# A change to a kernel

A Trainium2 kernel in Tile for eight cores. Each change is traced through the code before it is run; then its result is given, and at the end why.

## The inputs

From the reference program:

~~~python
kernel_name = 'mk_conv_attn_hybrid_d2_conv_nchw1024_r4_29b6e8'
~~~

The reference program's inputs, by name, type and shape, before any split over the cores:

~~~text
x: bfloat16 [16, 256, 14, 14]
L0_conv_w1: bfloat16 [64, 256, 1, 1]
L0_conv_b1: bfloat16 [64]
L0_conv_g1: bfloat16 [64]
L0_conv_be1: bfloat16 [64]
L0_conv_w2: bfloat16 [64, 64, 3, 3]
L0_conv_b2: bfloat16 [64]
L0_conv_g2: bfloat16 [64]
L0_conv_be2: bfloat16 [64]
L0_conv_w3: bfloat16 [256, 64, 1, 1]
L0_conv_b3: bfloat16 [256]
L0_conv_g3: bfloat16 [256]
L0_conv_be3: bfloat16 [256]
L0_conv_residual_scale: bfloat16 [1]
L1_attn_w_qkv: bfloat16 [256, 768]
L1_attn_w_out: bfloat16 [256, 256]
L1_attn_b_out: bfloat16 [256]
L1_ffn_gate_w: bfloat16 [256, 8]
L1_ffn_gate_b: bfloat16 [8]
L1_ffn_w1: bfloat16 [8, 256, 1024]
L1_ffn_b1: bfloat16 [8, 1024]
L1_ffn_w2: bfloat16 [8, 1024, 256]
L1_ffn_b2: bfloat16 [8, 256]
~~~

## The kernel

This version passes the check below. Parts that the changes do not touch are left out, as marked.

~~~python
import contextlib
from concourse import bass, mybir
from concourse.kernels.custom_comms.operand import get_peer_info
from concourse.libnrt import PhysicalAddress, logical_to_physical_core_id
ACT = mybir.ActivationFunctionType
ALU = mybir.AluOpType
AX = mybir.AxisListType
F32 = mybir.dt.float32
BF = mybir.dt.bfloat16
GROUPS = [list(range(8))]
CAP, XCAP = 128, 64
def input_shard_spec():
    return {"x": (("core_a", "core_b", "hbm"), None, None, None)}
def kernel(tc, ins, outs):
    nc = tc.nc
    out = outs[0]
    V, S, T, G = nc.vector, nc.scalar, nc.tensor, nc.gpsimd
    with tc.sbuf_pool(name="const", bufs=1) as cp, tc.sbuf_pool(name="act", bufs=1) as ap_, \
            tc.sbuf_pool(name="ffn", bufs=4) as fp, \
            contextlib.ExitStack() as stages:
        psB = stages.enter_context(tc.psum_pool(name="psB", bufs=4))
        stage = stages.enter_context(contextlib.ExitStack())
        psA = stage.enter_context(tc.psum_pool(name="psA", bufs=4))
        def psum(name, dt=F32):
            pool = psB if name[:2] in ("y1", "y2", "y3", "tp", "hq", "yp") else psA
            return pool.tile([128, 512 if dt == F32 else 1024], dt, name=name, tag="w")
        def sb(shape, dt, name):
            return ap_.tile(shape, dt, name=name)
        def after(inst, *others):
            for o in others:
                tc.add_manual_dep(inst.ins, o.ins.name, mybir.DependencyInfo(
                    mybir.DependencyClass.NoSync, mybir.DependencyReason.SCHED_ONLY), reason="order on the engine")
            return inst
        ident = cp.tile([128, 128], BF, name="ident")
        G.memset(ident[:], 1.0)
        G.affine_select(out=ident[:], in_=ident[:], compare_op=ALU.is_equal, fill=0.0,
                        base=0, pattern=[[-1, 128]], channel_multiplier=1)
        ident2 = cp.tile([64, 2, 64], BF, name="ident2")
        G.memset(ident2[:], 1.0)
        G.affine_select(out=ident2[:], in_=ident2[:], compare_op=ALU.is_equal, fill=0.0,
                        base=0, pattern=[[0, 2], [-1, 64]], channel_multiplier=1)
        id2 = ident2[:].rearrange("p a b -> p (a b)")
        def keep_warm(n, behind, to, start=False, cols=240):
            for _ in range(n):
                behind = after(T.matmul(to, ident[:], wqkv[:, 0, 0:cols], start=start, stop=True, skip_group_check=True), behind)
        w1n = cp.tile([64, 256], BF, name="w1n")
        nc.sync.dma_start(out=w1n[:], in_=ins["L0_conv_w1"][:].rearrange("o i a b -> o (i a b)"))
        x_sb = cp.tile([128, 2, 2, 196], BF, name="x_sb")
        for b, eng in enumerate((nc.scalar, nc.sync)):
            eng.dma_start(out=x_sb[:, b].rearrange("p j n -> p (j n)"),
                          in_=ins["x"][b].rearrange("(p j) h w -> p (j h w)", j=2))
        w2n = cp.tile([64, 2, 576], BF, name="w2n")
        nc.sync.dma_start(out=w2n[:], in_=ins["L0_conv_w2"][:].rearrange("o i a b -> o (i a b)").unsqueeze(1).to_broadcast([64, 2, 576]))
        rsb = cp.tile([128, 1], BF, name="rsb")
        nc.scalar.dma_start(out=rsb[:], in_=ins["L0_conv_residual_scale"][:].unsqueeze(0).to_broadcast([128, 1]))
        NP = 4
        prow = cp.tile([NP, 2, 64], BF, name="prow")
        for i, n, eng in ((0, "g1", nc.sync), (1, "be1", G), (2, "g2", nc.sync), (3, "be2", G)):
            eng.dma_start(out=prow[i:i + 1], in_=ins["L0_conv_" + n][:].unsqueeze(0).unsqueeze(1).to_broadcast([1, 2, 64]))
        wout = cp.tile([128, 2, 256], BF, name="wout")
        nc.sync.dma_start(out=wout[:], in_=ins["L1_attn_w_out"][:].rearrange("(c p) d -> p c d", p=128))
        gwb = cp.tile([128, 2, 8], BF, name="gwb")
        nc.sync.dma_start(out=gwb[:], in_=ins["L1_ffn_gate_w"][:].rearrange("(p j) e -> p j e", j=2))
        gbb = cp.tile([1, 8], BF, name="gbb")
        nc.sync.dma_start(out=gbb[:], in_=ins["L1_ffn_gate_b"][:].unsqueeze(0))
        colb = cp.tile([128, 3, 2], BF, name="colb")
        w3n = cp.tile([128, 2, 2, 64], BF, name="w3n")
        nc.sync.dma_start(out=w3n[:], in_=ins["L0_conv_w3"][:].rearrange("(m j) i a b -> m j (i a b)", j=2).unsqueeze(2).to_broadcast([128, 2, 2, 64]))
        for i, n in enumerate(["L0_conv_g3", "L0_conv_be3", "L1_attn_b_out"]):
            nc.sync.dma_start(out=colb[:, i, :], in_=ins[n][:].rearrange("(p j) -> p j", j=2))
        wqkv = cp.tile([128, 2, 768], BF, name="wqkv")
        nc.sync.dma_start(out=wqkv[:], in_=ins["L1_attn_w_qkv"][:].rearrange("(p j) f -> p j f", j=2))
        bo = cp.tile([1, 256], BF, name="bo")
        nc.sync.dma_start(out=bo[:], in_=ins["L1_attn_b_out"][:].unsqueeze(0))
        b1row = cp.tile([64, 128], BF, name="b1row")
        nc.sync.dma_start(out=b1row[:], in_=ins["L1_ffn_b1"][:].rearrange("e (c p) -> (e c) p", p=128))
        b2sb = cp.tile([8, 256], BF, name="b2sb")
        nc.sync.dma_start(out=b2sb[:], in_=ins["L1_ffn_b2"][:])
        eps = cp.tile([128, 1], F32, name="eps")
        V.memset(eps[:], 1e-5)
        ones = cp.tile([128, 128], BF, name="ones")
        V.memset(ones[:], 1.0 / 256)
        every = sb([128, 8, 784], BF, "every")
        hp = sb([128, 2, 16, 16], BF, "hp")
        V.memset(hp[:], 0.0)
        sp = cp.tile([128, 1], F32, name="sp")
        warm = cp.tile([128, 1], F32, name="warm")
        first = S.activation(out=warm[:], in_=eps[:], func=ACT.Softplus)
        soft = after(S.activation(out=sp[:], in_=rsb[:], func=ACT.Softplus), first)
        sqrt_in = after(S.activation(out=warm[:], in_=eps[:], func=ACT.Sqrt), soft)
        w1T = cp.tile([128, 2, 128], BF, name="w1T")
        pt = psum("pt1")
        for j in range(2):
            T.matmul(pt[:, j * 128:(j + 1) * 128], w1n[:].rearrange("o (p j) -> o j p", j=2)[:, j, :], id2, start=True, stop=True)
        V.tensor_copy(out=w1T[:].rearrange("p j o -> p (j o)"), in_=pt[:, 0:256])
        def exchange(mine, every):
            with tc.collective(replica_groups=GROUPS, shared_outs=[every[:]], sems=1) as cc:
                (recv,) = cc.sems
                inc = cc.remote_dma_broadcast_einops(every[:], mine[:], remote_sem=recv, repeat="R p f -> S p R f")
                cc.wait_inc(recv, inc, acquire=[every[:]])
        class BN:
            def __init__(self, k, name):
                self.k, self.name = k, name
                self.mine = sb([128, k, 2, 6], F32, name + "m")
                self.every = sb([128, 8, k * 12], F32, name + "e")
            def stats(self, i, b, y):
                self.last = V.bn_stats(out=self.mine[:, i, b, :], in_=y)
            def finish(self, gs, bes):
                k, name = self.k, self.name
                exchange(self.mine[:].rearrange("p k b s -> p (k b s)"), self.every)
# ... lines 111 to 129 left out
        par = cp.tile([128, NP], F32, name="par")
        pt4 = psum("pt4", BF)
        T.transpose(pt4[:, 0:NP], prow[:].rearrange("q a b -> q (a b)"), ident[0:NP, 0:NP])
        V.tensor_copy(out=par[:], in_=pt4[:, 0:NP])
        w2T = cp.tile([128, 9, 128], BF, name="w2T")
# ... lines 135 to 143 left out
        w3T = cp.tile([128, 2, 128], BF, name="w3T")
# ... lines 145 to 147 left out
        A, B = bn1.finish(par[:, 0:1], par[:, 1:2])
        after(bn1.root, w2act)
        def relu_split(ys, A, B, his, name):
            us = [sb([128, 196], F32, f"{name}{b}") for b in range(2)]
            prev = V.tensor_scalar(out=us[0][:], in0=ys[0][:, 0:196], scalar1=A[:], scalar2=B[:], op0=ALU.mult, op1=ALU.add)
            act = S.activation(out=us[1][:], in_=ys[1][:, 0:196], func=ACT.Identity, bias=B[:], scale=A[:])
            for u, hi in zip(us, his):
                uv = u[:].rearrange("p (h w) -> p h w", h=14)
                a = after(V.tensor_scalar(out=hi, in0=uv, scalar1=0.0, scalar2=None, op0=ALU.max), prev)
                prev = after(V.scalar_tensor_tensor(out=hi[64:128], in0=uv[64:128], scalar=0.0, in1=hi[64:128], op0=ALU.max, op1=ALU.subtract), a)
            return act
        def late(inst):
            tc.add_manual_dep(inst.ins, bn1.done.ins.name, mybir.DependencyInfo(
                mybir.DependencyClass.Sync, mybir.DependencyReason.DATA), reason="after the first exchange")
# ... lines 162 to 169 left out
        one_r = cp.tile([128, 128], BF, name="one_r")
        late(G.memset(one_r[:], 1.0))
        woutA = cp.tile([128, 2, 272], BF, name="woutA")
        for j in range(2):
            after(S.copy(out=woutA[:, :, j * 136:j * 136 + 128], in_=wout[:].rearrange("p c (m j) -> p j c m", j=2)[:, j]), u1a)
        identG = cp.tile([128, 2, 136], BF, name="identG")
# ... lines 176 to 178 left out
        after(S.copy(out=w3T[:].rearrange("p j o -> p (j o)"), in_=pt3[:, 0:256]), u1a)
        col = cp.tile([128, 2, 2], F32, name="col")
        after(V.tensor_scalar(out=col[:].rearrange("p a j -> p (a j)"), in0=colb[:, 0:2].rearrange("p a j -> p (a j)"), scalar1=sp[:],
                              scalar2=None, op0=ALU.mult), bn2.last)
        A, B = bn2.finish(par[:, 2:3], par[:, 3:4])
# ... lines 184 to 196 left out
        woutT = cp.tile([128, 2, 2, 128], BF, name="woutT")
        after(S.copy(out=woutT[:].rearrange("p j c i -> p (j c i)"), in_=wtp[:, 0:512]), u2a)
        wgp = psum("wgp")
        for c in range(2):
            for j in range(2):
                T.matmul(wgp[:, c * 8:(c + 1) * 8], woutT[:, j, c, :], gwb[:, j, :], start=j == 0, stop=j == 1)
        for j in range(2):
            T.matmul(wgp[0:98, 16:24], one_r[:, 0:98], gwb[:, j, :], start=j == 0, stop=j == 1)
        T.matmul(wgp[0:98, 24:32], one_r[0:1, 0:98], gbb[:], start=True, stop=True)
        for j in range(2):
            T.matmul(wgp[0:1, 32:40], colb[:, 2, j:j + 1], gwb[:, j, :], start=j == 0, stop=j == 1)
        wgf = cp.tile([128, 2, 8], F32, name="wgf")
        sgb = cp.tile([98, 2, 8], F32, name="sgb")
        bgf = cp.tile([1, 8], F32, name="bgf")
        bor = cp.tile([1, 272], BF, name="bor")
        after(V.tensor_copy(out=wgf[:].rearrange("p c e -> p (c e)"), in_=wgp[:, 0:16]), bn3.last)
        after(V.tensor_copy(out=sgb[:].rearrange("p c e -> p (c e)"), in_=wgp[0:98, 16:32]), bn3.last)
        after(V.tensor_copy(out=bgf[:], in_=wgp[0:1, 32:40]), bn3.last)
        for j in range(2):
            late(G.tensor_copy(out=bor[:, j * 136:j * 136 + 128], in_=bo[:].rearrange("o (m j) -> o j m", j=2)[:, j]))
        V.tensor_copy(out=bor[:, 128:136], in_=bgf[:])
        V.tensor_tensor(out=bor[:, 264:272], in0=bgf[:], in1=bor[:, 128:136], op=ALU.subtract)
        V.tensor_copy(out=woutA[:, :, 128:136], in_=wgf[:])
        V.tensor_tensor(out=woutA[:, :, 264:272], in0=wgf[:], in1=woutA[:, :, 128:136], op=ALU.subtract)
        b1c = cp.tile([128, 64], F32, name="b1c")
        pt5 = psum("pt5", BF)
        T.transpose(pt5[:, 0:64], b1row[:], ident[0:64, 0:64])
        S.copy(out=b1c[:], in_=pt5[:, 0:64])
        b2A = cp.tile([8, 2, 128], BF, name="b2A")
        late(G.tensor_copy(out=b2A[:], in_=b2sb[:].rearrange("e (m j) -> e j m", j=2)))
        mask = cp.tile([128, 8, 16], F32, name="mask")
        late(G.memset(mask[:], 1.0))
        late(G.affine_select(out=mask[:], in_=mask[:], compare_op=ALU.is_ge, fill=0.0,
                            base=0, pattern=[[-16, 8], [0, 16]], channel_multiplier=1))
        late(G.affine_select(out=mask[:], in_=mask[:], compare_op=ALU.is_ge, fill=0.0,
                            base=15, pattern=[[16, 8], [0, 16]], channel_multiplier=-1))
        upper = cp.tile([98, 98], BF, name="upper")
        late(G.memset(upper[:], 1.0))
        late(G.affine_select(out=upper[:], in_=upper[:], compare_op=ALU.is_ge, fill=0.0, base=0, pattern=[[1, 98]], channel_multiplier=-1))
        iota = cp.tile([128, CAP + XCAP], BF, name="iota")
        etie = cp.tile([128, 8], F32, name="etie")
        late(G.iota(etie[:], pattern=[[1, 8]], base=0, channel_multiplier=0, allow_small_or_imprecise_dtypes=True))
        late(G.tensor_scalar(out=etie[:], in0=etie[:], scalar1=1.0 / 16, scalar2=None, op0=ALU.mult))
        late(G.iota(iota[:], pattern=[[1, CAP + XCAP]], base=1, channel_multiplier=0, allow_small_or_imprecise_dtypes=True))
        late(G.memset(every[:], 0.0))
        A, B = bn3.finish(col[:, 0], col[:, 1])
        tu = sb([128, 2, 2, 196], F32, "tu")
        t1h = sb([128, 2, 2, 196], BF, "t1h")
        t1l = sb([128, 2, 2, 196], BF, "t1l")
        z = sb([128, 2, 2, 196], BF, "z")
        last = None
        tp = [psum(f"tp{i}") for i in range(4)]
        zero = cp.tile([1, 272], BF, name="zero")
        V.memset(zero[:], 0.0)
        for i in range(4):
            mm = T.matmul(tp[i][0:98, 0:272], one_r[0:1, 0:98], zero[:], start=True, stop=True)
            if i == 1:
                keep_warm(10, mm, tp[1][:, 272:512])
        idle = tp[3][:, 272:512]
        chan = lambda i: tp[i][0:98, 0:272].rearrange("p (j m) -> p j m", j=2)[:, :, 0:128]
        xb = sb([128, 2, 196], F32, "xb")
        yb = sb([128, 2, 196], F32, "yb")
        for j in range(2):
            V.tensor_scalar(out=xb[:, j], in0=x_sb[:, 0, j], scalar1=B[:, j:j + 1], scalar2=None, op0=ALU.add)
            S.activation(out=yb[:, j], in_=y3[1][:, j * 196:(j + 1) * 196], func=ACT.Identity, scale=A[:, j:j + 1], bias=B[:, j:j + 1])
        for j in range(2):
            V.scalar_tensor_tensor(out=tu[:, 0, j], in0=y3[0][:, j * 196:(j + 1) * 196], scalar=A[:, j:j + 1], in1=xb[:, j], op0=ALU.mult, op1=ALU.add)
        V.tensor_tensor(out=tu[:, 1], in0=yb[:], in1=x_sb[:, 1], op=ALU.add)
# ... lines 265 to 273 left out
        keep_warm(8, mm, psum("dm")[:, 0:240], True)
        def norms(src, bs_, mv, rs, nm, name):
            for k, t in enumerate(src):
                V.bn_stats(out=bs_[:, k, :], in_=t)
                V.bn_aggr(out=mv[:, k, :], in_=bs_[:, k, :])
            root = S.activation(out=rs[:, :, 0], in_=mv[:, :, 1], func=ACT.Sqrt, bias=eps[0:98])
            V.reciprocal(out=rs[:], in_=rs[:])
            V.scalar_tensor_tensor(out=nm[:], in0=mv[:, :, 0:1], scalar=-1.0, in1=rs[:], op0=ALU.mult, op1=ALU.mult)
            return root
        bs_, mv, rs, nm = ([sb([98, 2, n], F32, f"{x}1{b}") for b in range(2)] for x, n in (("bs", 6), ("mv", 2), ("rs", 1), ("nm", 1)))
        zt1 = [sb([98, 2, 256], BF, f"zt1{b}") for b in range(2)]
        chain, root = [], [None, None]
        def step(inst):
            if chain:
                after(inst, chain[-1])
            chain.append(inst)
        def stat(i):
            step(V.bn_stats(out=bs_[i // 2][:, i % 2, :], in_=chan(i)))
        def aggr(i):
            step(V.bn_aggr(out=mv[i // 2][:, i % 2, :], in_=bs_[i // 2][:, i % 2, :]))
            if i % 2:
                root[i // 2] = S.activation(out=rs[i // 2][:, :, 0], in_=mv[i // 2][:, :, 1], func=ACT.Sqrt, bias=eps[0:98])
        def scales(b):
            step(V.reciprocal(out=rs[b][:], in_=rs[b][:]))
            step(V.scalar_tensor_tensor(out=nm[b][:], in0=mv[b][:, :, 0:1], scalar=-1.0, in1=rs[b][:], op0=ALU.mult, op1=ALU.mult))
        def apply(b):
            zv = zt1[b][:].rearrange("p s (j m) -> p s j m", j=2)
            root.append(S.activation(out=zv[:, 0], in_=chan(2 * b), func=ACT.Identity, scale=rs[b][:, 0, :], bias=nm[b][:, 0, :]))
            step(V.tensor_scalar(out=zv[:, 1], in0=chan(2 * b + 1), scalar1=rs[b][:, 1, :], scalar2=nm[b][:, 1, :], op0=ALU.mult, op1=ALU.add))
        def flip(b):
            zp = psum("zp", BF)
            for s in range(2):
                for j in range(2):
                    T.transpose(zp[:, j * 196 + s * 98:j * 196 + (s + 1) * 98], zt1[b][:, s, j * 128:(j + 1) * 128], ident[0:98, 0:98])
            step(V.tensor_copy(out=z[:, b].rearrange("p j n -> p (j n)"), in_=zp[:, 0:392]))
        stat(0), stat(1), aggr(0), aggr(1), stat(2), scales(0), stat(3), aggr(2), aggr(3), apply(0), scales(1), apply(1), flip(0), flip(1)
        root = root[-1]
        w1s = [cp.tile([128, 2, 1024], BF, name=f"w1s{e}") for e in range(8)]
        w2s = [cp.tile([128, 8, 256], BF, name=f"w2s{e}") for e in range(8)]
        for e in range(8):
            d1 = nc.sync.dma_start(out=w1s[e][:], in_=ins["L1_ffn_w1"][e].rearrange("(p j) f -> p j f", j=2))
            d2 = nc.sync.dma_start(out=w2s[e][:], in_=ins["L1_ffn_w2"][e].rearrange("(c p) d -> p c d", p=128))
            for d in (d1, d2):
                tc.add_manual_dep(d.ins, last.ins.name, mybir.DependencyInfo(
                    mybir.DependencyClass.Sync, mybir.DependencyReason.DATA), reason="after the exchanges")
        after(S.activation(out=warm[:], in_=eps[:], func=ACT.Exp), root)
        oT = sb([128, 2, 392], BF, "oT")
        R = range(2)
# ... lines 322 to 380 left out
        stage.close()
        pacc = stages.enter_context(tc.psum_pool(name="acc", bufs=1, reuse_waits="tile"))
        psA = stages.enter_context(tc.psum_pool(name="psC", bufs=2, reuse_waits="tile"))
        acc = [pacc.tile([128, 512], F32, name=f"acc{b}") for b in range(2)]
        for b in range(2):
# ... lines 386 to 395 left out
        bs_, mv, rs, nm = sb([98, 4, 6], F32, "bs2"), sb([98, 4, 2], F32, "mv2"), sb([98, 4, 1], F32, "rs2"), sb([98, 4, 1], F32, "nm2")
        bc = lambda t: t.to_broadcast([98, 4, 8])
        bc4 = lambda t: t.unsqueeze(1).to_broadcast([98, 4, 8])
        le = sb([98, 4, 8], F32, "le")
        root2 = norms([chan(i) for i in range(4)], bs_, mv, rs, nm, "n2")
        lc = sb([98, 4, 8], F32, "lc")
        V.scalar_tensor_tensor(out=lc[:], in0=bc(mv[:, :, 0:1]), scalar=-1.0, in1=bc4(sgb[:, 0, :]), op0=ALU.mult, op1=ALU.mult)
        for i in range(4):
            V.tensor_tensor(out=le[:, i], in0=lc[:, i], in1=tp[i][0:98, 128:136], op=ALU.add)
            V.tensor_tensor(out=le[:, i], in0=le[:, i], in1=tp[i][0:98, 264:272], op=ALU.add)
        V.tensor_tensor(out=le[:], in0=le[:], in1=bc(rs[:]), op=ALU.mult)
        V.tensor_tensor(out=le[:], in0=le[:], in1=bc4(sgb[:, 1, :]), op=ALU.add)
        m8 = sb([98, 4, 8], F32, "m8")
        for i in range(4):
            V.max(out=m8[:, i, :], in_=le[:, i, :])
        msk = sb([98, 4, 8], BF, "msk")
        V.tensor_tensor(out=msk[:], in0=le[:], in1=bc(m8[:, :, 1:2]), op=ALU.is_ge)
        with tc.manual_schedule(engines={mybir.EngineType.PE}):
            pp = psum("pp")
            T.matmul(pp[0:98, 0:32], upper[:], msk[:].rearrange("p i e -> p (i e)"), start=True, stop=False)
            for i in range(3):
                T.matmul(pp[0:98, (i + 1) * 8:32], one_r[0:98, 0:98], msk[:, i:i + 1, :].to_broadcast([98, 3 - i, 8]), start=False, stop=i == 2)
            pos = sb([98, 4, 8], F32, "pos")
            V.tensor_tensor(out=pos[:], in0=pp[0:98, 0:32].rearrange("p (i e) -> p i e", e=8), in1=msk[:], op=ALU.mult)
            for i in range(4):
                counts = T.matmul(cn[:, 0:8], one_r[0:98, 0:128], msk[:, i, :], start=i == 0, stop=i == 3)
            keep_warm(4, counts, acc[1][:, 392:512], cols=120)
            zt = sb([98, 4, 256], BF, "zt")
            for i in range(4):
                S.activation(out=zt[:, i, :].rearrange("p (j m) -> p j m", j=2), in_=chan(i), func=ACT.Identity, scale=rs[:, i, :], bias=nm[:, i, :])
                if i == 0:
                    after(S.activation(out=warm[:], in_=eps[:], func=ACT.Gelu), root2)
            P = [sb([98, 4, CAP], BF, f"P{e}") for e in range(8)]
            def select(e, eng):
                for i in range(4):
                    inst = eng.tensor_scalar(out=P[e][:, i, :], in0=iota[0:98, 0:CAP], scalar1=pos[:, i, e:e + 1], scalar2=None, op0=ALU.is_equal)
                return inst
            chosen = select(0, V)
            cnt = sb([128, 8], F32, "cnt")
            after(V.tensor_tensor(out=cnt[:], in0=cn[:, 0:8], in1=etie[:], op=ALU.add), chosen)
            for e in range(1, 8):
                select(e, G)
            comb = sb([98, 4, 8], BF, "comb")
            combT = sb([8, 392], BF, "combT")
            def fullest():
                top, oh = sb([128, 8], F32, "top"), sb([128, 8], F32, "oh")
                after(V.max(out=top[:], in_=cnt[:]), copies[2])
                full = sb([128, 8], mybir.dt.uint32, "full")
                V.max_index(out=full[:], in_max=top[:], in_values=cnt[:])
                more, over = sb([1, 2], mybir.dt.int32, "more"), sb([1, 10], F32, "over")
                V.tensor_scalar(out=over[:, 0:8], in0=cnt[0:1], scalar1=CAP + 0.75, scalar2=None, op0=ALU.is_ge)
                V.tensor_reduce(out=over[:, 8:9], in_=over[:, 0:8], axis=AX.X, op=ALU.add)
                V.tensor_copy(out=more[:, 1:2], in_=over[:, 8:9])
                V.scalar_tensor_tensor(out=more[:, 0:1], in0=top[0:1, 1:2], scalar=float(XCAP), in1=top[0:1, 0:1], op0=ALU.add, op1=ALU.max)
                w1s.append(cp.tile([128, 2, 1024], BF, name="w1x"))
                w2s.append(cp.tile([128, 8, 256], BF, name="w2x"))
                fx = nc.sync.value_load(full[0:1, 0:1], min_val=0, max_val=7)
                nc.sync.dma_start(out=w1s[8][:], in_=ins["L1_ffn_w1"][bass.ds(fx, 1)].rearrange("o (p j) f -> p (o j) f", j=2))
                nc.sync.dma_start(out=w2s[8][:], in_=ins["L1_ffn_w2"][bass.ds(fx, 1)].rearrange("o (c p) d -> p (o c) d", p=128))
                V.tensor_scalar(out=oh[:], in0=cnt[:], scalar1=top[:, 0:1], scalar2=None, op0=ALU.is_ge)
                b1v = b1c[:].rearrange("p (e f) -> p f e", f=8)
                def choose(out, values, one, tmp, op):
                    V.tensor_tensor(out=tmp[:], in0=values, in1=one.unsqueeze(1).to_broadcast(list(tmp.shape)), op=ALU.mult)
                    V.tensor_reduce(out=out, in_=tmp[:], axis=AX.X, op=op)
                pick, posx, combx = sb([98, 4, 8], F32, "pick"), sb([98, 4], F32, "posx"), sb([98, 4, 1], BF, "combx")
                pickc, b1p, b1x = sb([98, 4, 8], BF, "pickc"), sb([128, 8, 8], F32, "b1p"), sb([128, 8], F32, "b1x")
                choose(posx[:], pos[:], oh[0:98], pick, ALU.max)
                choose(combx[:, :, 0], comb[:], oh[0:98], pickc, ALU.max)
                choose(b1x[:], b1v, oh[:], b1p, ALU.add)
                P.append(sb([98, 4, XCAP], BF, "Px"))
                for i in range(4):
                    G.tensor_scalar(out=P[8][:, i, :], in0=iota[0:98, CAP:CAP + XCAP], scalar1=posx[:, i:i + 1], scalar2=None, op0=ALU.is_equal)
                return b1v, choose, top, oh, full, more, pick, posx, combx, b1p, b1x
            caps = [CAP] * 8 + [XCAP]
            bias1 = lambda e, F: b1c[:, e * 8 + F:e * 8 + F + 1] if e < 8 else b1x[:, F:F + 1]
            weight = lambda e, i: comb[:, i, e:e + 1] if e < 8 else combx[:, i, :]
            hs, cts, ys, copies, inorder = {}, {}, {}, {}, {}
            def gather(e):
                gx, n = psum("gx"), caps[e]
                for j in range(2):
                    for i in range(4):
                        inorder[e] = T.matmul(gx[:, j * n:(j + 1) * n], zt[:, i, j * 128:(j + 1) * 128], P[e][:, i, :], start=i == 0, stop=i == 3)
                xg = fp.tile([128, 2, n], BF, name=f"xg{n}", bufs=3)
                copies[e] = V.tensor_copy(out=xg[:].rearrange("p j n -> p (j n)"), in_=gx[:, 0:2 * n])
                return xg
            def up(e, xg):
                n = caps[e]
                h = hs[e] = fp.tile([128, 8, n], BF, name=f"h{n}", bufs=3)
                for f4 in range(2):
                    hq = psum("hq")
                    for f in range(4):
                        F = f4 * 4 + f
                        for j in range(2):
                            T.matmul(hq[:, f * n:(f + 1) * n], w1s[e][:, j, F * 128:(F + 1) * 128], xg[:, j, :], start=j == 0, stop=j == 1)
                    for f in range(4):
                        F = f4 * 4 + f
                        S.activation(out=h[:, F, :], in_=hq[:, f * n:(f + 1) * n], func=ACT.Gelu, bias=bias1(e, F))
            def back(e):
                ct, n = psum("ct", BF), caps[e]
                for i in range(4):
                    T.transpose(ct[0:n, i * 98:(i + 1) * 98], P[e][:, i, :], ident[0:98, 0:98])
                c = cts[e] = fp.tile([128, 392], BF, name="cts", bufs=3)
                V.tensor_copy(out=c[0:n], in_=ct[0:n, 0:392])
            def down(e):
                yp, n = psum("yp"), caps[e]
                for i in range(4):
                    T.matmul(yp[0:n, 256:257], P[e][:, i, :], weight(e, i), start=i == 0, stop=i == 3)
                for f in range(8):
                    T.matmul(yp[0:n, 0:256], hs[e][:, f, :], w2s[e][:, f, :], start=f == 0, stop=f == 7)
                y = ys[e] = fp.tile([128, 2, 128], BF, name="y", bufs=3)
                for j in (slice(0, 1), slice(1, 2)) if e == 8 else (slice(0, 2),):
                    V.tensor_scalar(out=y[0:n, j], in0=yp[0:n, 0:256].rearrange("p (m j) -> p j m", j=2)[:, j], scalar1=yp[0:n, 256:257],
                                    scalar2=None, op0=ALU.mult)
            def scatter(e):
                n = caps[e]
                for b in range(2):
                    for j in range(2):
                        T.matmul(acc[b][:, j * 196:(j + 1) * 196], ys[e][0:n, j, :], cts[e][0:n, b * 196:(b + 1) * 196],
                                 start=False, stop=True, skip_group_check=True)
            xgs = {0: gather(0)}
            keep_warm(6, inorder[0], acc[1][:, 392:512], cols=120)
            after(V.tensor_tensor(out=le[:], in0=le[:], in1=bc(m8[:, :, 0:1]), op=ALU.subtract), copies[0])
            S.activation(out=le[:], in_=le[:], func=ACT.Tanh, scale=0.5)
            den = sb([98, 4, 8], F32, "den")
            V.tensor_scalar(out=den[:], in0=le[:], scalar1=-1.0, scalar2=1.0, op0=ALU.mult, op1=ALU.add)
            V.reciprocal(out=den[:], in_=den[:])
            V.scalar_tensor_tensor(out=le[:], in0=le[:], scalar=1.0, in1=den[:], op0=ALU.add, op1=ALU.mult)
            Sm = sb([98, 4, 2], F32, "Sm")
            V.tensor_reduce(out=Sm[:, :, 0], in_=le[:], axis=AX.X, op=ALU.add)
            V.tensor_tensor(out=le[:], in0=le[:], in1=msk[:], op=ALU.mult)
            V.tensor_reduce(out=Sm[:, :, 1], in_=le[:], axis=AX.X, op=ALU.add)
            V.scalar_tensor_tensor(out=Sm[:, :, 0], in0=Sm[:, :, 0], scalar=1e-9, in1=Sm[:, :, 1], op0=ALU.mult, op1=ALU.add)
            V.reciprocal(out=Sm[:, :, 0], in_=Sm[:, :, 0])
            V.tensor_tensor(out=comb[:], in0=le[:], in1=bc(Sm[:, :, 0:1]), op=ALU.mult)
            for e in range(11):
                if e < 9:
                    up(e, xgs.pop(e))
                    if e < 8:
                        xgs[e + 1] = gather(e + 1)
                    back(e)
                    if e == 0:
                        keep_warm(6, inorder[1], acc[1][:, 392:512], cols=120)
                if e == 1:
                    b1v, choose, top, oh, full, more, pick, posx, combx, b1p, b1x = fullest()
                if 2 <= e <= 8:
                    scatter(e - 2)
                if e == 2:
                    ctp = psum("ctp", BF)
                    for i in range(4):
                        T.transpose(ctp[0:8, i * 98:(i + 1) * 98], comb[:, i, :], ident[0:98, 0:98])
                    V.tensor_copy(out=combT[:], in_=ctp[0:8, 0:392])
                if e == 3:
                    for b in range(2):
                        for j in range(2):
                            T.matmul(acc[b][:, j * 196:(j + 1) * 196], b2A[:, j, :], combT[:, b * 196:(b + 1) * 196],
                                     start=False, stop=True, skip_group_check=True)
                if 1 <= e <= 9:
                    down(e - 1)
                if e >= 9:
                    scatter(e - 2)
                if e == 9:
                    left = nc.values_load(more[0:1, 0:1], min_val=0, max_val=1000)
        with tc.If(left > CAP + XCAP):
            thr, wr = sb([98, 8], F32, "thr"), sb([98, 4, 8], F32, "wr")
            V.tensor_scalar(out=thr[:], in0=oh[0:98], scalar1=float(XCAP), scalar2=CAP + 0.5, op0=ALU.mult, op1=ALU.add)
            V.tensor_tensor(out=wr[:], in0=pos[:], in1=bc4(thr[:]), op=ALU.is_ge)
            V.tensor_tensor(out=wr[:], in0=wr[:], in1=comb[:], op=ALU.mult)
            zb, rest = sb([128, 2, 392], BF, "zb"), sb([98, 4, 256], F32, "rest")
            V.memset(rest[:], 0.0)
            for j in range(2):
                zq = psum("hq_z", BF)
                for i in range(4):
                    T.transpose(zq[:, i * 98:(i + 1) * 98], zt[:, i, j * 128:(j + 1) * 128], ident[0:98, 0:98])
                V.tensor_copy(out=zb[:, j], in_=zq[:, 0:392])
            hd, wx = sb([128, 8, 392], BF, "hd"), sb([98, 4], F32, "wx")
            rounds = nc.values_load(more[0:1, 1:2], min_val=0, max_val=8)
            with tc.For_i(0, rounds) as r:
                fr = nc.sync.value_load(full[0:1, bass.ds(r, 1)], min_val=0, max_val=7)
                nc.sync.dma_start(out=w1s[8][:], in_=ins["L1_ffn_w1"][bass.ds(fr, 1)].rearrange("o (p j) f -> p (o j) f", j=2))
                nc.sync.dma_start(out=w2s[8][:], in_=ins["L1_ffn_w2"][bass.ds(fr, 1)].rearrange("o (c p) d -> p (o c) d", p=128))
                V.tensor_scalar(out=oh[:], in0=cnt[:], scalar1=top[:, bass.ds(r, 1)], scalar2=None, op0=ALU.is_equal)
                choose(b1x[:], b1v, oh[:], b1p, ALU.add)
                choose(wx[:], wr[:], oh[0:98], pick, ALU.max)
                for F in range(8):
                    hq = psum("hq_r")
                    for j in range(2):
                        T.matmul(hq[:, 0:392], w1s[8][:, j, F * 128:(F + 1) * 128], zb[:, j], start=j == 0, stop=j == 1)
                    S.activation(out=hd[:, F], in_=hq[:, 0:392], func=ACT.Gelu, bias=b1x[:, F:F + 1])
                for i in range(4):
                    yq = psum("yp_r")
                    for F in range(8):
                        T.matmul(yq[0:98, 0:256], hd[:, F, i * 98:(i + 1) * 98], w2s[8][:, F, :], start=F == 0, stop=F == 7)
                    V.scalar_tensor_tensor(out=rest[:, i], in0=yq[0:98, 0:256], scalar=wx[:, i:i + 1], in1=rest[:, i], op0=ALU.mult, op1=ALU.add)
            restb = sb([98, 4, 256], BF, "restb")
            V.tensor_copy(out=restb[:], in_=rest[:])
            for j in range(2):
                for i in range(4):
                    T.matmul(acc[i // 2][:, j * 196 + i % 2 * 98:j * 196 + (i % 2 + 1) * 98], restb[:, i].rearrange("t (m j) -> t j m", j=2)[:, j], ident[0:98, 0:98],
                             start=False, stop=True, skip_group_check=True)
        res = sb([128, 2, 2, 196], BF, "res")
        for b, copy in enumerate((V.tensor_copy, S.copy)):
            copy(out=res[:, b].rearrange("p j n -> p (j n)"), in_=acc[b][:, 0:392])
        flat, ev = res[:].rearrange("p b j n -> p b (j n)"), every[:].rearrange("p r (b f) -> p r b f", b=2)
        groups = [(b, slice(h * 64, (h + 1) * 64)) for b in range(2) for h in range(2)]
        with tc.collective(replica_groups=GROUPS, shared_outs=[every[:]], sems=4) as cc:
            for arm in tc.SwitchCoreId([mybir.EngineType.Pool]):
                rank = arm.logical % 8
# ... lines 603 to 607 left out
                for sem, (b, h) in zip(cc.sems, groups):
                    if rank:
                        to = get_peer_info(arm.pa, chip[0])
                        cc.remote_dma(ev[h, rank, b, :], flat[h, b, :], remote_sem=sem, pid=to.peer_pid, routing_id=to.peer_routing_id,
                                      dma_engine_mask=to.peer_dma_mask)
                    else:
                        cc.wait_inc(sem, total, acquire=[ev[h, :, b, :]])
        ov = out[:].rearrange("(r b) (p j) h w -> b p r (j h w)", b=2, j=2)
# ... lines 616 to 620 left out
~~~

## The check

Each version is built for the chip and then run in the instruction-level simulator with its race detector on. The run must end, and the outputs must be finite and agree with the reference within bounds. A version can fail by a data race, a semaphore race, a deadlock, NaN or inf, wrong values, a read of memory that it has not written, or a refusal by the build. The simulator fills memory that was never written with NaN and refuses most reads of bytes that still belong to an earlier tile. Tile gives a tile its slot at its first write; tiles of one tag take their slots in the order in which the code first writes them, while other ready work may be reordered; a deadlock over slots is found when the kernel is built.

## Change 1, to the kernel above

~~~diff
--- before.py
+++ after.py
@@ -16,7 +16,7 @@
     out = outs[0]
     V, S, T, G = nc.vector, nc.scalar, nc.tensor, nc.gpsimd
     with tc.sbuf_pool(name="const", bufs=1) as cp, tc.sbuf_pool(name="act", bufs=1) as ap_, \
-            tc.sbuf_pool(name="ffn", bufs=4) as fp, \
+            tc.sbuf_pool(name="ffn", bufs=4) as fp, tc.tile_pool(name="rows", bufs=1, space=bass.MemoryType.DRAM) as dp, \
             contextlib.ExitStack() as stages:
         psB = stages.enter_context(tc.psum_pool(name="psB", bufs=4))
         stage = stages.enter_context(contextlib.ExitStack())
@@ -74,8 +74,9 @@
         nc.sync.dma_start(out=bo[:], in_=ins["L1_attn_b_out"][:].unsqueeze(0))
         b1row = cp.tile([64, 128], BF, name="b1row")
         nc.sync.dma_start(out=b1row[:], in_=ins["L1_ffn_b1"][:].rearrange("e (c p) -> (e c) p", p=128))
-        b2sb = cp.tile([8, 256], BF, name="b2sb")
-        nc.sync.dma_start(out=b2sb[:], in_=ins["L1_ffn_b2"][:])
+        b2B = cp.tile([128, 9, 256], BF, name="b2B")
+        nc.sync.dma_start(out=b2B[:, 0:8].rearrange("p e d -> p (e d)"),
+                          in_=ins["L1_ffn_b2"][:].rearrange("e d -> (e d)").unsqueeze(0).to_broadcast([128, 2048]))
         eps = cp.tile([128, 1], F32, name="eps")
         V.memset(eps[:], 1e-5)
         ones = cp.tile([128, 128], BF, name="ones")
@@ -222,8 +223,6 @@
         pt5 = psum("pt5", BF)
         T.transpose(pt5[:, 0:64], b1row[:], ident[0:64, 0:64])
         S.copy(out=b1c[:], in_=pt5[:, 0:64])
-        b2A = cp.tile([8, 2, 128], BF, name="b2A")
-        late(G.tensor_copy(out=b2A[:], in_=b2sb[:].rearrange("e (m j) -> e j m", j=2)))
         mask = cp.tile([128, 8, 16], F32, name="mask")
         late(G.memset(mask[:], 1.0))
         late(G.affine_select(out=mask[:], in_=mask[:], compare_op=ALU.is_ge, fill=0.0,
@@ -233,6 +232,8 @@
         upper = cp.tile([98, 98], BF, name="upper")
         late(G.memset(upper[:], 1.0))
         late(G.affine_select(out=upper[:], in_=upper[:], compare_op=ALU.is_ge, fill=0.0, base=0, pattern=[[1, 98]], channel_multiplier=-1))
+        slot = cp.tile([128, 1], F32, name="slot")
+        late(G.iota(slot[:], pattern=[[0, 1]], base=1, channel_multiplier=1, allow_small_or_imprecise_dtypes=True))
         iota = cp.tile([128, CAP + XCAP], BF, name="iota")
         etie = cp.tile([128, 8], F32, name="etie")
         late(G.iota(etie[:], pattern=[[1, 8]], base=0, channel_multiplier=0, allow_small_or_imprecise_dtypes=True))
@@ -422,9 +423,23 @@
             keep_warm(4, counts, acc[1][:, 392:512], cols=120)
             zt = sb([98, 4, 256], BF, "zt")
             for i in range(4):
-                S.activation(out=zt[:, i, :].rearrange("p (j m) -> p j m", j=2), in_=chan(i), func=ACT.Identity, scale=rs[:, i, :], bias=nm[:, i, :])
+                ztl = S.activation(out=zt[:, i, :].rearrange("p (j m) -> p j m", j=2), in_=chan(i), func=ACT.Identity, scale=rs[:, i, :], bias=nm[:, i, :])
                 if i == 0:
                     after(S.activation(out=warm[:], in_=eps[:], func=ACT.Gelu), root2)
+            posb = sb([98, 4, 8], BF, "posb")
+            rowT = [sb([8, 392], BF, f"rowT{k}") for k in range(2)]
+            rowD = [dp.tile([8, 392], BF, name=f"rowD{k}") for k in range(2)]
+            rowB = [sb([128, 8, 392], BF, f"rowB{k}") for k in range(2)]
+            def spread_rows(k, values, name):
+                tq = psum(name, BF)
+                for i in range(4):
+                    T.transpose(tq[0:8, i * 98:(i + 1) * 98], values[:, i, :], ident[0:98, 0:98])
+                done = V.tensor_copy(out=rowT[k][:], in_=tq[0:8, 0:392])
+                nc.sync.dma_start(out=rowD[k][:], in_=rowT[k][:])
+                for h in range(2):
+                    nc.sync.dma_start(out=rowB[k][:, 4 * h:4 * h + 4].rearrange("p e n -> p (e n)"),
+                                      in_=rowD[k][4 * h:4 * h + 4].rearrange("e n -> (e n)").unsqueeze(0).to_broadcast([128, 4 * 392]))
+                return done
             P = [sb([98, 4, CAP], BF, f"P{e}") for e in range(8)]
             def select(e, eng):
                 for i in range(4):
@@ -433,10 +448,11 @@
             chosen = select(0, V)
             cnt = sb([128, 8], F32, "cnt")
             after(V.tensor_tensor(out=cnt[:], in0=cn[:, 0:8], in1=etie[:], op=ALU.add), chosen)
+            posi = after(S.copy(out=posb[:], in_=pos[:]), ztl)
             for e in range(1, 8):
                 select(e, G)
             comb = sb([98, 4, 8], BF, "comb")
-            combT = sb([8, 392], BF, "combT")
+            Pw = [sb([98, 4, XCAP], BF, "Pxw")]
             def fullest():
                 top, oh = sb([128, 8], F32, "top"), sb([128, 8], F32, "oh")
                 after(V.max(out=top[:], in_=cnt[:]), copies[2])
@@ -452,23 +468,24 @@
                 fx = nc.sync.value_load(full[0:1, 0:1], min_val=0, max_val=7)
                 nc.sync.dma_start(out=w1s[8][:], in_=ins["L1_ffn_w1"][bass.ds(fx, 1)].rearrange("o (p j) f -> p (o j) f", j=2))
                 nc.sync.dma_start(out=w2s[8][:], in_=ins["L1_ffn_w2"][bass.ds(fx, 1)].rearrange("o (c p) d -> p (o c) d", p=128))
+                nc.sync.dma_start(out=b2B[:, 8], in_=ins["L1_ffn_b2"][bass.ds(fx, 1)].to_broadcast([128, 256]))
                 V.tensor_scalar(out=oh[:], in0=cnt[:], scalar1=top[:, 0:1], scalar2=None, op0=ALU.is_ge)
                 b1v = b1c[:].rearrange("p (e f) -> p f e", f=8)
                 def choose(out, values, one, tmp, op):
                     V.tensor_tensor(out=tmp[:], in0=values, in1=one.unsqueeze(1).to_broadcast(list(tmp.shape)), op=ALU.mult)
                     V.tensor_reduce(out=out, in_=tmp[:], axis=AX.X, op=op)
-                pick, posx, combx = sb([98, 4, 8], F32, "pick"), sb([98, 4], F32, "posx"), sb([98, 4, 1], BF, "combx")
-                pickc, b1p, b1x = sb([98, 4, 8], BF, "pickc"), sb([128, 8, 8], F32, "b1p"), sb([128, 8], F32, "b1x")
+                pick, posx, combx = sb([98, 4, 8], F32, "pick"), sb([98, 4], F32, "posx"), sb([98, 4, 1], F32, "combx")
+                pickc, b1p, b1x = sb([98, 4, 8], F32, "pickc"), sb([128, 8, 8], F32, "b1p"), sb([128, 8], F32, "b1x")
                 choose(posx[:], pos[:], oh[0:98], pick, ALU.max)
                 choose(combx[:, :, 0], comb[:], oh[0:98], pickc, ALU.max)
                 choose(b1x[:], b1v, oh[:], b1p, ALU.add)
                 P.append(sb([98, 4, XCAP], BF, "Px"))
                 for i in range(4):
                     G.tensor_scalar(out=P[8][:, i, :], in0=iota[0:98, CAP:CAP + XCAP], scalar1=posx[:, i:i + 1], scalar2=None, op0=ALU.is_equal)
+                    G.tensor_scalar(out=Pw[0][:, i, :], in0=P[8][:, i, :], scalar1=combx[:, i, :], scalar2=None, op0=ALU.mult)
                 return b1v, choose, top, oh, full, more, pick, posx, combx, b1p, b1x
             caps = [CAP] * 8 + [XCAP]
             bias1 = lambda e, F: b1c[:, e * 8 + F:e * 8 + F + 1] if e < 8 else b1x[:, F:F + 1]
-            weight = lambda e, i: comb[:, i, e:e + 1] if e < 8 else combx[:, i, :]
             hs, cts, ys, copies, inorder = {}, {}, {}, {}, {}
             def gather(e):
                 gx, n = psum("gx"), caps[e]
@@ -491,21 +508,22 @@
                         F = f4 * 4 + f
                         S.activation(out=h[:, F, :], in_=hq[:, f * n:(f + 1) * n], func=ACT.Gelu, bias=bias1(e, F))
             def back(e):
+                c = cts[e] = fp.tile([128, 392], BF, name="cts", bufs=3)
+                if e < 8:
+                    V.scalar_tensor_tensor(out=c[:], in0=rowB[0][:, e], scalar=slot[:], in1=rowB[1][:, e], op0=ALU.is_equal, op1=ALU.mult)
+                    return
                 ct, n = psum("ct", BF), caps[e]
                 for i in range(4):
-                    T.transpose(ct[0:n, i * 98:(i + 1) * 98], P[e][:, i, :], ident[0:98, 0:98])
-                c = cts[e] = fp.tile([128, 392], BF, name="cts", bufs=3)
+                    T.transpose(ct[0:n, i * 98:(i + 1) * 98], Pw[0][:, i, :], ident[0:98, 0:98])
                 V.tensor_copy(out=c[0:n], in_=ct[0:n, 0:392])
             def down(e):
                 yp, n = psum("yp"), caps[e]
-                for i in range(4):
-                    T.matmul(yp[0:n, 256:257], P[e][:, i, :], weight(e, i), start=i == 0, stop=i == 3)
                 for f in range(8):
                     T.matmul(yp[0:n, 0:256], hs[e][:, f, :], w2s[e][:, f, :], start=f == 0, stop=f == 7)
-                y = ys[e] = fp.tile([128, 2, 128], BF, name="y", bufs=3)
+                y = ys[e] = fp.tile([128, 2, 128], BF, name="y", bufs=4)
                 for j in (slice(0, 1), slice(1, 2)) if e == 8 else (slice(0, 2),):
-                    V.tensor_scalar(out=y[0:n, j], in0=yp[0:n, 0:256].rearrange("p (m j) -> p j m", j=2)[:, j], scalar1=yp[0:n, 256:257],
-                                    scalar2=None, op0=ALU.mult)
+                    V.tensor_tensor(out=y[0:n, j], in0=yp[0:n, 0:256].rearrange("p (m j) -> p j m", j=2)[:, j],
+                                    in1=b2B[0:n, e].rearrange("p (m j) -> p j m", j=2)[:, j], op=ALU.add)
             def scatter(e):
                 n = caps[e]
                 for b in range(2):
@@ -513,6 +531,7 @@
                         T.matmul(acc[b][:, j * 196:(j + 1) * 196], ys[e][0:n, j, :], cts[e][0:n, b * 196:(b + 1) * 196],
                                  start=False, stop=True, skip_group_check=True)
             xgs = {0: gather(0)}
+            spread_rows(0, posb, "pt_p")
             keep_warm(6, inorder[0], acc[1][:, 392:512], cols=120)
             after(V.tensor_tensor(out=le[:], in0=le[:], in1=bc(m8[:, :, 0:1]), op=ALU.subtract), copies[0])
             S.activation(out=le[:], in_=le[:], func=ACT.Tanh, scale=0.5)
@@ -532,27 +551,26 @@
                     up(e, xgs.pop(e))
                     if e < 8:
                         xgs[e + 1] = gather(e + 1)
-                    back(e)
+                    if e >= 2:
+                        back(e - 2)
                     if e == 0:
                         keep_warm(6, inorder[1], acc[1][:, 392:512], cols=120)
                 if e == 1:
                     b1v, choose, top, oh, full, more, pick, posx, combx, b1p, b1x = fullest()
-                if 2 <= e <= 8:
-                    scatter(e - 2)
-                if e == 2:
-                    ctp = psum("ctp", BF)
-                    for i in range(4):
-                        T.transpose(ctp[0:8, i * 98:(i + 1) * 98], comb[:, i, :], ident[0:98, 0:98])
-                    V.tensor_copy(out=combT[:], in_=ctp[0:8, 0:392])
-                if e == 3:
-                    for b in range(2):
-                        for j in range(2):
-                            T.matmul(acc[b][:, j * 196:(j + 1) * 196], b2A[:, j, :], combT[:, b * 196:(b + 1) * 196],
-                                     start=False, stop=True, skip_group_check=True)
+                if e == 1:
+                    spread_rows(1, comb, "pt_c")
+                if 3 <= e <= 8:
+                    scatter(e - 3)
+                if e == 8:
+                    back(8)
                 if 1 <= e <= 9:
                     down(e - 1)
-                if e >= 9:
-                    scatter(e - 2)
+                if e == 9:
+                    back(7)
+                    scatter(6)
+                    scatter(7)
+                if e == 10:
+                    scatter(8)
                 if e == 9:
                     left = nc.values_load(more[0:1, 0:1], min_val=0, max_val=1000)
         with tc.If(left > CAP + XCAP):
@@ -567,12 +585,13 @@
                 for i in range(4):
                     T.transpose(zq[:, i * 98:(i + 1) * 98], zt[:, i, j * 128:(j + 1) * 128], ident[0:98, 0:98])
                 V.tensor_copy(out=zb[:, j], in_=zq[:, 0:392])
-            hd, wx = sb([128, 8, 392], BF, "hd"), sb([98, 4], F32, "wx")
+            hd, wx, yb2 = rowB[0], sb([98, 4], F32, "wx"), sb([98, 256], F32, "yb2")
             rounds = nc.values_load(more[0:1, 1:2], min_val=0, max_val=8)
             with tc.For_i(0, rounds) as r:
                 fr = nc.sync.value_load(full[0:1, bass.ds(r, 1)], min_val=0, max_val=7)
                 nc.sync.dma_start(out=w1s[8][:], in_=ins["L1_ffn_w1"][bass.ds(fr, 1)].rearrange("o (p j) f -> p (o j) f", j=2))
                 nc.sync.dma_start(out=w2s[8][:], in_=ins["L1_ffn_w2"][bass.ds(fr, 1)].rearrange("o (c p) d -> p (o c) d", p=128))
+                nc.sync.dma_start(out=b2B[:, 8], in_=ins["L1_ffn_b2"][bass.ds(fr, 1)].to_broadcast([128, 256]))
                 V.tensor_scalar(out=oh[:], in0=cnt[:], scalar1=top[:, bass.ds(r, 1)], scalar2=None, op0=ALU.is_equal)
                 choose(b1x[:], b1v, oh[:], b1p, ALU.add)
                 choose(wx[:], wr[:], oh[0:98], pick, ALU.max)
@@ -585,7 +604,8 @@
                     yq = psum("yp_r")
                     for F in range(8):
                         T.matmul(yq[0:98, 0:256], hd[:, F, i * 98:(i + 1) * 98], w2s[8][:, F, :], start=F == 0, stop=F == 7)
-                    V.scalar_tensor_tensor(out=rest[:, i], in0=yq[0:98, 0:256], scalar=wx[:, i:i + 1], in1=rest[:, i], op0=ALU.mult, op1=ALU.add)
+                    V.tensor_tensor(out=yb2[:], in0=yq[0:98, 0:256], in1=b2B[0:98, 8], op=ALU.add)
+                    V.scalar_tensor_tensor(out=rest[:, i], in0=yb2[:], scalar=wx[:, i:i + 1], in1=rest[:, i], op0=ALU.mult, op1=ALU.add)
             restb = sb([98, 4, 256], BF, "restb")
             V.tensor_copy(out=restb[:], in_=rest[:])
             for j in range(2):
~~~

### Trace

1. Hunks in order.
 - A DRAM pool `dp` is opened with `bufs=1`.
 - `b2sb` [8,256] becomes `b2B` [128,9,256], with slots 0 to 7 loaded by broadcast; `b2A` goes.
 - `slot` [128,1] F32 is an iota on G.
 - `ztl` names the last zt activation; `posb`, `rowT`, `rowD`, `rowB` and `spread_rows` are new.
 - `posb` is copied on S. `combT` goes and `Pw` comes.
 - `fullest` loads `b2B[:, 8]`, makes `combx`/`pickc` F32 and writes `Pw[0]`.
 - `back` builds `cts` on V for e < 8; `down` adds b2 in place of the weight; `y` has 4 buffers.
 - The e loop is reordered.
 - In the If, `hd` is `rowB[0]`, and `yb2` and a reload of `b2B[:, 8]` are added.

2. Meaning of the new `cts`. `rowB[0][:, e]` holds, on every partition, the 392 positions for expert e; `slot` holds 1..128. `is_equal` followed by `mult` with `rowB[1][:, e]` gives the gate weight at (slot, token). Token order: `rowT` columns are i*98+t, the same order the old transposes of `P[e]` produced. Unchosen tokens have pos 0, because pos was multiplied by `msk`, and no slot is 0.

3. Does bf16 harm `posb`? Positions reach at most 392. Integers to 256 are exact; 257 and above round to 256 or more, so never into 1..128. The 129..192 range for expert 8 comes from `posx`, taken from the F32 `pos`. No false match can arise.

4. Is b2 counted once per chosen token? Formerly `b2A`×`combT` added it for all choices.
 - Slots 1..128: `y = yp + b2B[0:n, e]`, then multiplied by the weight through `cts`.
 - Positions 129..192 of the fullest expert: `y[8]` uses `b2B[0:64, 8]`, and `Pw[0]` = `P[8]`·`combx` carries the weight.
 - Remaining tokens: the If adds `b2B[0:98, 8]` into `yb2` and multiplies by `wx`.
 An empty slot has a y of b2 plus the network at zero, finite, but its `cts` row is all zero. The `(m j) -> j m` order matches on both operands of `down`. Sums agree.

5. Operands. `down`'s `tensor_tensor` has one PSUM input and one SBUF input, which respects the limit of one PSUM tensor input. The `scalar_tensor_tensor` in `back` has two SBUF inputs both starting at partition 0 and an F32 pointer scalar. The G multiply reads only SBUF, with an F32 `combx`. The reduces go to F32. The transposes write bf16 [8,98] blocks at even offsets into a BF tile: 784 bytes, one bank. The Trainium skill's PSUM page says 2-byte transposes write pairs; 98 is even, so every pair is aligned. The DMAs are bf16 to bf16 on sync, with no cast, and touch no PSUM.

6. First writes. `rowB[k]` is filled in two halves, h = 0 for experts 0..3 and h = 1 for 4..7, each 4·392 = 1568 elements per partition; all 8 rows are covered. `rowD[k]` is written whole before the two reads. The DMA page of the Trainium skill warns that one queue does not order a read after a write; here `rowD` is a pool tile, so the write and read are tracked accesses and the wait is generated. `b2B[:, 8]` is loaded in `fullest` at e = 1 and first read at e = 9.

7. `cts`, 3 slots. First writes run 0,1,2 (e = 2,3,4), 3,4,5,6 (e = 5..8), then 8 (e = 8), then 7 (e = 9). `scatter(e-3)` at e = 3..8 handles 0..5. Trip e = 5: `back(3)` takes the slot of 0, scattered at e = 3. Trip e = 8: `back(6)` takes the slot of 3 (scattered at e = 6); `back(8)` takes that of 4 (e = 7). Trip e = 9: `back(7)` takes that of 5 (e = 8). No write needs a scatter that follows it on PE. Only partitions 0:64 of `cts[8]` are written, and `scatter(8)` reads only 0:64.

8. `y`, 4 slots. y0 at e = 1, y1 at 2, y2 at 3, y3 at 4, y4 at 5 after `scatter(0)` (e = 3). y8 at e = 9 takes the slot of y4, scattered at e = 7. Three buffers would also have held; nothing cyclic. Every expert is scattered once: 0..5, 6, 7 at e = 9, and 8 at e = 10.

9. psC, 2 slots, with PE in written order. "pt" names go to psA, which is psC by now: after `cn` and `pp`, both read on V before `gather(0)` in the code, come gx0, pt_p, gx1, gx2, pt_c, gx3, ..., gx8, ct. gx1 needs `copies[0]`; gx2 needs the `rowT[0]` copy; pt_c needs `copies[1]`; gx3 needs `copies[2]`. None of these V copies needs later PE work: the `xg` slots before gx3 are fresh, and `xg` 3 needs only `up(0)`. pt_p waits on `posb`, written by S after `ztl`, which depends on `tp` and `pos`, both earlier.

10. Could PE stop at pt_c for `comb`? The `comb` chain needs `copies[0]`, tanh on S and `msk`: all produced without anything after pt_c. `fullest` needs `copies[2]`, from `gather(2)`, which precedes it at e = 1. `gather(8)` at e = 7 needs `P[8]` on G, where `Pw` writes interleave and need `comb`, already due at e = 1. SP holds the `full` load before the `rowD[1]` DMAs, but `full` depends only on `cnt` and `copies[2]`. `scatter(0)` at e = 3 waits on `rowB[1]`, and that arrives through V, SP and pt_c, all earlier. No cycle.

11. `hd = rowB[0]`: shape [128,8,392] BF equals the old `hd`. Its last reader as positions is `back(7)`, before the If; the writes in the loop are tracked against it. `b2B[:, 8]` is rewritten each round and read in the same round by `yb2`.

12. Space: rowB 12544 less hd 6272, b2B +4608 less 1024, and about 3 KiB of small tiles; near 12.7 KiB net. The nine expert weight pairs are 73728 bytes and the other printed tiles are small, so growth fits on what is printed; the attention tiles are left out.

13. Weighing: no fault emerges. The riskiest access is the DRAM round trip `rowD[k]`, closed by `dp.tile`, which makes it a tracked tile. The dynamic broadcast `[bass.ds(fx, 1)].to_broadcast([128, 256])` expands a size-1 leading dimension, a legal repeating source. The forecast is a pass.

Verdict before the run: it passes the check (chance of passing: 80 in 100).

### Result

The version passed the check.

## Why change 1 passed

A near version produced NaN or inf:

~~~text
concourse.bass_interp.WorkerFailure: Worker process crashed during simulation: 1 (exit code 1), 2 (exit code 1), 3 (exit code 1), 4 (exit code 1), 5 (exit code 1), 6 (exit code 1), 7 (exit code 1), 8 (exit code 1)
Worker 1 raised bass_rust.NonfiniteError: ct_1339 has 18816 nan elements, 75%
(The other workers' errors are in this exception's `raised`, and on stderr.)
~~~

From that version to this one:

~~~diff
--- before.py
+++ after.py
@@ -483,5 +483,5 @@
                 for i in range(4):
                     G.tensor_scalar(out=P[8][:, i, :], in0=iota[0:98, CAP:CAP + XCAP], scalar1=posx[:, i:i + 1], scalar2=None, op0=ALU.is_equal)
-                G.tensor_scalar(out=Pw[0][:, i, :], in0=P[8][:, i, :], scalar1=combx[:, i, :], scalar2=None, op0=ALU.mult)
+                    G.tensor_scalar(out=Pw[0][:, i, :], in0=P[8][:, i, :], scalar1=combx[:, i, :], scalar2=None, op0=ALU.mult)
                 return b1v, choose, top, oh, full, more, pick, posx, combx, b1p, b1x
             caps = [CAP] * 8 + [XCAP]
~~~

The place that broke in the near version is the new weighted selector `Pw[0]`, a [98, 4, 64] tile that only one line of the code writes, on G. `back(8)` transposes all four blocks: `T.transpose(ct[0:n, i * 98:(i + 1) * 98], Pw[0][:, i, :], ...)` for i = 0..3. In the passing version, `G.tensor_scalar(out=Pw[0][:, i, :], ...)` stands inside the `for i in range(4)` loop of `fullest`, after the `P[8]` write, so each block is written before it is read.

In the near version the line is dedented. It runs once, after the loop, with i = 3, and blocks 0, 1 and 2 are never written. The message fits exactly: n = 64, and three blocks of 98 columns give 64·3·98 = 18816 NaN elements of 64·392 = 25088, which is 75%. The tile it names, `ct`, is the output of those transposes. The deciding rule comes from the statement of the check: never-written memory holds NaN.

The other experts do not use `Pw`. Their `cts` come from `rowB[0]` and `rowB[1]`, each filled by two DMAs of 4·392 elements per partition. `Pw[0]` is written in `fullest` at e = 1 and read by `back(8)` at e = 8; Tile's tracked dependency orders the two.

On a chip. No chip run of this version is shown, and a pass in the simulator leaves that open.

The trace in hindsight. The forecast was right. Steps 2 and 4 settle the arithmetic, and steps 7 to 10 the slot order and the absence of a cycle. The recount agrees on the 784-byte transposes, the 12544 and 6272 bytes, the 73728 bytes of weights, and the `cts` order 0..6, 8, 7.

The gap is in step 6, which checks first writes for `rowB`, `rowD` and `b2B` but not for `Pw[0]`, where the near version failed. Step 4 takes "`Pw[0]` = `P[8]`·`combx`" without running i over 0..3. Step 12 could not count the left-out tiles; the result settles that space suffices in the build.

To carry over. When a change adds a tile that is filled block by block in a loop and read block by block elsewhere, run both loops and check that the filling line lies inside its loop and covers every index the reader uses.
